# A change to a kernel

A Trainium2 kernel in Tile. Each change is traced through the code before it is run; then its result is given, and at the end why.

## The inputs

From the reference program:

~~~python
kernel_name = 'mk_decoder_preln_d1_seqx_r8_d90bc3'
~~~

The reference program's inputs, by name, type and shape:

~~~text
x: float32 [64, 64, 128]
ctx_1024: float32 [64, 64, 128]
L0_attn_W_DQ: float32 [128, 32]
L0_attn_b_DQ: float32 [32]
L0_attn_W_UQ: float32 [32, 1024]
L0_attn_b_UQ: float32 [1024]
L0_attn_W_DKV: float32 [128, 32]
L0_attn_b_DKV: float32 [32]
L0_attn_W_UK: float32 [32, 1024]
L0_attn_b_UK: float32 [1024]
L0_attn_W_UV: float32 [32, 1024]
L0_attn_b_UV: float32 [1024]
L0_attn_W_QR: float32 [32, 256]
L0_attn_b_QR: float32 [256]
L0_attn_W_KR: float32 [128, 32]
L0_attn_b_KR: float32 [32]
L0_attn_W_O: float32 [1024, 128]
L0_attn_b_O: float32 [128]
L0_xattn_Wg: float32 [128, 8]
L0_xattn_bg: float32 [8]
L0_xattn_W1: float32 [8, 128, 512]
L0_xattn_b1: float32 [8, 512]
L0_xattn_W2: float32 [8, 512, 128]
L0_xattn_b2: float32 [8, 128]
L0_ffn_gate_w: float32 [32, 128]
L0_ffn_gate_bias: float32 [32]
L0_ffn_w_gate: float32 [32, 64, 128]
L0_ffn_w_up: float32 [32, 64, 128]
L0_ffn_w_down: float32 [32, 128, 64]
L0_ffn_sh_gate: float32 [128, 128]
L0_ffn_sh_up: float32 [128, 128]
L0_ffn_sh_down: float32 [128, 128]
~~~

## The kernel

This version passes the check below. Parts that the changes do not touch are left out, as marked.

~~~python
import math
from contextlib import ExitStack
import concourse.bass as bass
import concourse.tile as tile
from concourse import mybir
from concourse.masks import make_identity
from concourse._compat import with_exitstack
F32 = mybir.dt.float32
F32R = mybir.dt.float32r
BF16 = mybir.dt.bfloat16
I32 = mybir.dt.int32
U32 = mybir.dt.uint32
DRAM = bass.MemoryType.DRAM
AF = mybir.ActivationFunctionType
ALU = mybir.AluOpType
AX = mybir.AxisListType
PSUM = bass.MemoryType.PSUM
P = 128
D = 128
B, S = 64, 64
TOK = B * S
TB = 512
NBLK = TOK // TB
NB = TB // S
NT = TB // P
NTT = TOK // P
H = 8
NQ = H // 2
DC = 32
DK = DC + 1
KA = DC + 2 * DK
HG = 3
NG = (H + HG - 1) // HG
EX = 8
TOPK = 2
XT = 512
XC = XT // P
NX = (TOPK * TOK + EX * (XT - 1)) // XT
FC = 4
ER = 32
NCH = ER // 2
GR = 8
EPS = 1e-5
NEVER = -3.0e38
@with_exitstack
def decoder_kernel(ctx: ExitStack, tc: tile.TileContext, a: dict, out: bass.AP):
    nc = tc.nc
    wp = ctx.enter_context(tc.tile_pool(name="weights", bufs=1))
    sm = ctx.enter_context(tc.tile_pool(name="small", bufs=1))
    dram = ctx.enter_context(tc.tile_pool(name="dram", bufs=1, space=DRAM))
    def load(pool, name, shape, src=None, eng=None):
        t = pool.tile(shape, F32, tag=name, name=name)
        (eng or nc.sync).dma_start(out=t, in_=a[name] if src is None else src)
        return t
    def in_tiles(ap, blk):
        return ap[blk * TB : (blk + 1) * TB, :].rearrange("(n p) d -> p n d", p=P)
    xs = wp.tile([P, NTT, D], F32, tag="xs", name="xs")
    def xblk(blk):
        return xs[:, blk * NT : (blk + 1) * NT, :]
    nc.sync.dma_start(out=xblk(0), in_=in_tiles(a["x"], 0))
    ident = wp.tile([P, P], F32, tag="ident", name="ident")
    make_identity(nc, ident)
    neg_half = wp.tile([P, NT], F32, tag="neg_half", name="neg_half")
    nc.gpsimd.memset(neg_half, -0.5)
    def per_row(ap, shape):
        return ap.unsqueeze(ap.ndim).to_broadcast(shape)
    def pair(pool, name, shape):
        return [pool.tile(shape, F32R, tag=name + x, name=name + x) for x in "hl"]
    def split(hi, lo, src, hi_eng=None, lo_eng=None):
        if hi_eng is nc.vector:
            nc.vector.tensor_copy(hi, src)
        else:
            nc.scalar.copy(hi, src)
        (lo_eng or nc.vector).tensor_tensor(lo, src, hi, ALU.subtract)
    def mm3(out, w, x, start, stop):
        nc.tensor.matmul(out, lhsT=w[0], rhs=x[0], start=start, stop=False)
        nc.tensor.matmul(out, lhsT=w[0], rhs=x[1], start=False, stop=False)
        nc.tensor.matmul(out, lhsT=w[1], rhs=x[0], start=False, stop=stop)
    def moments(x):
        nt = x.shape[1]
        stats = sm.tile([P, NT, 6], F32, tag="stats", name="stats", bufs=2)
        mv = sm.tile([P, NT, 2], F32, tag="mv", name="mv", bufs=3)
        for n in range(nt):
            nc.vector.bn_stats(stats[:, n, :], x[:, n, :])
            nc.vector.bn_aggr(mv[:, n, :], stats[:, n, :])
        ve = sm.tile([P, NT], F32, tag="ve", name="ve", bufs=2)
        nc.vector.tensor_scalar(ve[:, 0:nt], mv[:, 0:nt, 1], EPS, None, ALU.add)
        rstd = sm.tile([P, NT], F32, tag="rstd", name="rstd", bufs=3)
        nc.gpsimd.tensor_tensor(rstd[:, 0:nt], ve[:, 0:nt], neg_half[:, 0:nt], ALU.pow)
        return mv, rstd
    def scaled(x, mv, rstd, pool, tag, bufs):
        xn = pool.tile([P, x.shape[1], D], F32, tag=tag, name=tag, bufs=bufs)
        for n in range(x.shape[1]):
            nc.vector.tensor_scalar(xn[:, n, :], x[:, n, :], mv[:, n, 0:1], rstd[:, n : n + 1], ALU.subtract, ALU.mult)
        return xn
    def scaled_act(x, mv, rstd, pool, tag, bufs):
        n = x.shape[1]
        off = sm.tile([P, NT], F32, tag="off", name="off", bufs=2)
        nc.vector.scalar_tensor_tensor(off[:, 0:n], mv[:, 0:n, 0], -1.0, rstd[:, 0:n], ALU.mult, ALU.mult)
        xn = pool.tile([P, n, D], F32, tag=tag, name=tag, bufs=bufs)
        for i in range(n):
            nc.scalar.activation(
                xn[:, i, :], x[:, i, :], AF.Identity, bias=off[:, i : i + 1], scale=rstd[:, i : i + 1]
            )
        return xn
    def transposed(src, ps, tag, cols=NT):
        pt = ps.tile([D, cols * P], F32, tag=tag, name="pt")
        for n in range(cols):
            nc.tensor.transpose(pt[:, n * P : (n + 1) * P], src[:, n, :], ident)
        return pt
    def transposed_back(yT, ps, tag, cols=NT):
        pt = ps.tile([P, cols, D], F32, tag=tag, name="pt")
        for n in range(cols):
            nc.tensor.transpose(pt[:, n, :], yT[:, n * P : (n + 1) * P], ident)
        return pt
    def drain(g):
        for _ in g:
            pass
    def together(main, n_main, side, n_side):
        done = 0
        for i, _ in enumerate(main):
            while side is not None and done < (i + 1) * n_side / n_main:
                if next(side, "end") == "end":
                    side = None
                done += 1
        if side is not None:
            drain(side)
    slots = dram.tile([NX * XT, D], F32, tag="slots", name="slots")
    results = dram.tile([NX * XT, D], F32, tag="results", name="results")
    slot = [wp.tile([P, NTT], U32, tag=f"slot{k}", name=f"slot{k}") for k in range(TOPK)]
    weight = [wp.tile([P, NTT], F32, tag=f"weight{k}", name=f"weight{k}") for k in range(TOPK)]
    expert = wp.tile([P, NX], I32, tag="expert", name="expert")
    tri = wp.tile([P, EX * EX], F32, tag="tri", name="tri")
    ctx_a = ExitStack()
    wa = ctx_a.enter_context(tc.tile_pool(name="attn_w", bufs=1))
    aa = ctx_a.enter_context(tc.tile_pool(name="attn_a", bufs=2))
    ps = ctx_a.enter_context(tc.tile_pool(name="ps_attn", bufs=1, space=PSUM))
    rt = ctx_a.enter_context(tc.tile_pool(name="route", bufs=1))
    ctx_p = ExitStack()
    prep = ctx_p.enter_context(tc.tile_pool(name="prep", bufs=1))
    w_qk = load(prep, "w_qk", [P, H * (KA + DC + 1)])
    w_in = load(wa, "w_in", [P, KA + P + 2])
    w_cq, w_z = w_in[:, 0:KA], w_in[:, KA : KA + P]
    b_cq, b_z = (w_in[:, KA + P + i : KA + P + i + 1] for i in range(2))
    w_uq = w_qk[:, 0 : H * KA].rearrange("p (h c) -> p h c", c=KA)
    w_uk = w_qk[:, H * KA : H * (KA + DC)].rearrange("p (h c) -> p h c", c=DC)
    b_uk = w_qk[:, H * (KA + DC) :]
    m = prep.tile([P, H, KA], F32, tag="m_f", name="m_f")
    for r in (DC, 3 * DC):
        nc.sync.dma_start(out=m[r : r + DC], in_=a["w_qr"])
    nc.sync.dma_start(out=xblk(1), in_=in_tiles(a["x"], 1))
    own = load(prep, "own", [HG * DK, HG])
    w_vo = prep.tile([P, H * (S + D + 1)], F32, tag="w_vo", name="w_vo")
    w_uv = w_vo[:, 0 : H * S].rearrange("p (h c) -> p h c", c=S)
    w_o = w_vo[:, H * S : H * (S + D)].rearrange("p (h c) -> p h c", c=D)
    b_uv = w_vo[:, H * (S + D) :]
    b_o = load(prep, "b_o", [1, D])
    wg = load(rt, "wg", [D, EX])
    bg = load(rt, "bg", [EX, 1])
    m_hl = pair(wa, "m", [P, H, DK])
    ms_hl = pair(prep, "ms", [P, H, KA])
    vo = wa.tile([S + 1, NQ, D], F32, tag="vo", name="vo")
    b_k = wa.tile([HG * DK, NG], F32, tag="b_k", name="b_k")
    bs_k = prep.tile([KA, H], F32, tag="bs_k", name="bs_k")
    CTX = 4
    def context(blk):
        t = rt.tile([D, TB], F32, tag="ctx", name="ctx", bufs=CTX)
        nc.sync.dma_start(out=t, in_=a["ctxT"][:, blk * TB : (blk + 1) * TB])
        return t
    ctxs = {b: context(b) for b in range(CTX)}
    nc.sync.dma_start(out=w_vo, in_=a["w_vo"])
    def groups():
        return [(g, HG * g, min(HG, H - HG * g)) for g in range(NG)]
    UB = 2
    units = [[0], [1]] + [[b, b + 1] for b in range(2, NBLK, UB)]
    kz2 = [wa.tile([KA, H, UB * NB, S], F32R, tag="kz0", name="kz0")]
    cq2 = [wa.tile([KA, UB * NB, 2, S], F32R, tag=f"cq{k}", name=f"cq{k}") for k in range(2)]
    zb2 = [wa.tile([P, UB * NB, 2, DC], F32, tag=f"zb{k}", name=f"zb{k}") for k in range(2)]
    az3 = [wa.tile([S + 1, NQ, P], F32, tag=f"az{k}", name=f"az{k}") for k in range(3)]
    def blank(k, eng):
        eng.memset(cq2[k].bitcast(F32)[:, :, 1, :], 0.0)
        eng.memset(zb2[k], 0.0)
    def place(blk):
        return (0 if blk < 2 else blk // UB % 2), blk % UB * NB
    def seqs(blk):
        return slice(place(blk)[1], place(blk)[1] + NB)
    SL = 5
    agenda = {}
    def plan(at, fn, *args):
        agenda.setdefault(at, []).append((fn, args))
    def prepare_scores():
        for i in range(2):
            hs = slice(i * H // 2, (i + 1) * H // 2)
            pm = ps.tile([DC, H // 2, KA], F32, tag="a", name="pm", bufs=2)
            for h in range(H // 2):
                g = i * H // 2 + h
                nc.tensor.matmul(pm[:, h, :], lhsT=w_uk[:, g, :], rhs=w_uq[:, g, :], start=True, stop=True)
            nc.vector.tensor_copy(m[0:DC, hs], pm)
            nc.scalar.copy(m[2 * DC : 3 * DC, hs], pm)
        pb = ps.tile([KA, H], F32, tag="e", name="pbs")
        for h in range(H):
            nc.tensor.matmul(pb[:, h : h + 1], lhsT=w_uq[:, h, :], rhs=b_uk[:, h : h + 1], start=True, stop=True)
        nc.vector.tensor_copy(bs_k, pb)
    def prepare_packed():
        once = slice(DC, DC + DK)
        for t, ts in zip(m_hl, ms_hl):
            nc.gpsimd.tensor_copy(t, ts[:, :, once])
        pb = ps.tile([HG * DK, NG, HG], F32, tag="e", name="pb")
        for g, h, n in groups():
            nc.tensor.matmul(
                pb[0 : n * DK, g, 0:n], lhsT=w1q[:, h : h + n, :].rearrange("p h c -> p (h c)"),
                rhs=b_uk[:, h : h + n], start=True, stop=True,
            )
        for g, h, n in groups():
            t = prep.tile([HG * DK, HG], F32, tag="b_own", name="b_own", bufs=NG)
            nc.vector.tensor_tensor(t[0 : n * DK, 0:n], pb[0 : n * DK, g, 0:n], own[0 : n * DK, 0:n], ALU.mult)
            nc.vector.tensor_reduce(b_k[0 : n * DK, g : g + 1], t[0 : n * DK, 0:n], AX.X, ALU.add)
    def prepare_values():
        pv = ps.tile([S, NQ, D], F32, tag="a", name="pv", bufs=2)
        for q in range(NQ):
            for j in range(2):
                h = 2 * q + j
                nc.tensor.matmul(pv[:, q, :], lhsT=w_uv[:, h, :], rhs=w_o[:, h, :], start=j == 0, stop=j == 1)
        nc.scalar.copy(vo[0:S], pv)
    def prepare_offset():
        pb = ps.tile([1, D], F32, tag="e", name="pbx")
        for h in range(H):
            nc.tensor.matmul(pb, lhsT=b_uv[:, h : h + 1], rhs=w_o[:, h, :], start=h == 0, stop=h == H - 1)
        nc.vector.tensor_tensor(vo[S : S + 1, 0, :], pb, b_o, ALU.add)
    lns, xTs, zs, held, done = {}, {}, {}, {}, {('k', 0)}
    def ln_moments(blk, part):
        if part == 0:
            lns[blk] = [
                sm.tile(s, F32, tag=n, name=n, bufs=3)
                for n, s in (("l_stats", [P, NT, 6]), ("l_mv", [P, NT, 2]), ("l_rstd", [P, NT]), ("l_off", [P, NT]))
            ]
        stats, mv, rstd, off = lns[blk]
        if part < 2:
            for n in range(2 * part, 2 * part + 2):
                nc.vector.bn_stats(stats[:, n, :], xblk(blk)[:, n, :])
        elif part == 2:
            for n in range(NT):
                nc.vector.bn_aggr(mv[:, n, :], stats[:, n, :])
            nc.vector.tensor_scalar(rstd, mv[:, :, 1], EPS, None, ALU.add)
            nc.gpsimd.tensor_tensor(rstd, rstd, neg_half, ALU.pow)
        else:
            nc.vector.scalar_tensor_tensor(off, mv[:, :, 0], -1.0, rstd, ALU.mult, ALU.mult)
    def ln_scale(blk, part):
        if part == 0:
            held["xn", blk] = aa.tile([P, NT, D], F32, tag="xn", name="xn", bufs=2)
        _, _, rstd, off = lns[blk]
        for n in range(2 * part, 2 * part + 2):
            nc.scalar.activation(
                held["xn", blk][:, n, :], xblk(blk)[:, n, :], AF.Identity, bias=off[:, n : n + 1],
                scale=rstd[:, n : n + 1],
            )
    def x_turned(blk, part):
        if part == 0:
            held["x", blk] = transposed_in(held.pop(("xn", blk)))
        elif part == 1:
            xTs[blk] = aa.tile([D, TB], F32, tag="xT", name="xT", bufs=2)
            nc.scalar.copy(xTs[blk], held.pop(("x", blk)))
    def transposed_in(xn):
        pt = ps.tile([D, TB], F32, tag="a", name="pt", bufs=2)
        for n in range(NT):
            nc.tensor.transpose(pt[:, n * P : (n + 1) * P], xn[:, n, :], ident)
        return pt
    def queries(blk, part):
        cq = cq2[place(blk)[0]][:, seqs(blk), 0, :]
        if part == 0:
            pq = held["q", blk] = ps.tile([KA, NB, S], F32, tag="a", name="pq", bufs=2)
            nc.tensor.matmul(pq.rearrange("p b t -> p (b t)"), lhsT=w_cq, rhs=xTs[blk], start=True, stop=True)
        elif part == 1:
            nc.scalar.activation(cq, held["q", blk], AF.Identity, bias=b_cq[0:KA])
        else:
            pq = held.pop(("q", blk))
            done.add(('q', blk))
            nc.vector.scalar_tensor_tensor(cq[0:DC], pq[0:DC], b_cq[0:DC], cq[0:DC], ALU.add, ALU.subtract)
    def z_unit(blk):
        return blk // UB if blk > 1 else -blk
    def latents(blk, part):
        unit = z_unit(blk)
        if part == 0:
            if unit not in zs:
                zs[unit] = aa.tile([P, UB, TB], F32R, tag="z", name="z", bufs=2)
            pz = held["z", blk] = ps.tile([P, TB], F32, tag="a", name="pz", bufs=2)
            nc.tensor.matmul(pz, lhsT=w_z, rhs=xTs[blk], start=True, stop=True)
        z = zs[unit][:, blk % UB]
        if part == 1:
            nc.scalar.activation(z, held["z", blk], AF.Identity, bias=b_z)
        elif part == 2:
            pz = held.pop(("z", blk))
            nc.vector.scalar_tensor_tensor(z[S:P], pz[S:P], b_z[S:P], z[S:P], ALU.add, ALU.subtract)
    def head_keys(h, part):
        kz = kz2[0][:, h, seqs(0), :]
        if part == 0:
            pk = held["k", h] = ps.tile([KA, NB, S], F32, tag=("b", "c")[h % 2], name="pks", bufs=2 - h % 2)
            o, z = pk.rearrange("p b t -> p (b t)"), zs[0]
            nc.tensor.matmul(o, lhsT=ms_hl[0][:, h, :], rhs=z[:, 0], start=True, stop=False)
            nc.tensor.matmul(o, lhsT=ms_hl[1][0:S, h, :], rhs=z[0:S, 0], start=False, stop=True)
        elif part == 1:
            nc.scalar.activation(kz, held["k", h], AF.Identity, bias=bs_k[:, h : h + 1])
        else:
            pk = held.pop(("k", h))
            r = slice(2 * DC, KA - 1)
            nc.vector.scalar_tensor_tensor(kz[r], pk[r], bs_k[r, h : h + 1], kz[r], ALU.add, ALU.subtract)
    def group_keys(u, g, i, part):
        h0, hn = HG * g, min(HG, H - HG * g)
        unit, rows, b = units[u], hn * DK, b_k[0 : hn * DK, g : g + 1]
        if part == 0:
            if i == 0:
                held["kk", u, g] = [
                    aa.tile([HG * DK, UB, TB], F32R, tag=f"kk{x}", name=f"kk{x}", bufs=2) for x in "hl"
                ]
            pk = held["pk", u, g, i] = ps.tile([HG * DK, TB], F32, tag="a", name="pk", bufs=2)
            w = [t[:, h0 : h0 + hn, :].rearrange("p h c -> p (h c)") for t in m_hl]
            z = zs[z_unit(unit[0])][:, unit[i] % UB]
            nc.tensor.matmul(pk[0:rows], lhsT=w[0], rhs=z, start=True, stop=False)
            nc.tensor.matmul(pk[0:rows], lhsT=w[1][0:S], rhs=z[0:S], start=False, stop=True)
        elif part == 1:
            nc.scalar.activation(
                held["kk", u, g][0][0:rows, i], held["pk", u, g, i][0:rows], AF.Identity, bias=b
            )
        else:
            pk, kk = held.pop(("pk", u, g, i)), held["kk", u, g]
            nc.vector.scalar_tensor_tensor(kk[1][0:rows, i], pk[0:rows], b, kk[0][0:rows, i], ALU.add, ALU.subtract)
            if i == len(unit) - 1:
                n, kz = len(unit), kz2[place(unit[0])[0]]
                all_seqs = slice(seqs(unit[0]).start, seqs(unit[-1]).stop)
                d = [dram.tile([HG * DK, UB * TB], F32, tag=f"kd{x}", name=f"kd{x}", bufs=3) for x in "hl"]
                for x, t in zip(d, kk):
                    nc.sync.dma_start(
                        out=x[0:rows, 0 : n * TB], in_=t[0:rows, 0:n].rearrange("c i t -> c (i t)").bitcast(F32)
                    )
                for r0, width, x in ((0, DC, d[0]), (DC, DK, d[0]), (DC + DK, DK, d[1])):
                    nc.sync.dma_start(
                        out=kz[r0 : r0 + width, h0 : h0 + hn, all_seqs, :].rearrange("c h b t -> c h (b t)").bitcast(F32),
                        in_=x[0:rows, 0 : n * TB].rearrange("(h c) t -> c h t", c=DK)[0:width],
                    )
                held.pop(("kk", u, g))
                if g == NG - 1:
                    done.update(('k', b) for b in unit)
    def block_values(blk, part):
        k, s0 = place(blk)
        if part == 0:
            pv = held["v", blk] = ps.tile([P, NT, DC], F32, tag="e", name="pv")
            z = zs[z_unit(blk)][:, blk % UB]
            for t in range(NT):
                nc.tensor.matmul(pv[:, t, :], lhsT=z[:, t * P : (t + 1) * P], rhs=whole, start=True, stop=True)
        else:
            o = part - 1
            for j in range(2):
                nc.scalar.copy(
                    zb2[k][j * S : (j + 1) * S, s0 + o : s0 + NB : 2, j, :], held["v", blk][o * S : (o + 1) * S]
                )
            if o:
                held.pop(("v", blk))
                done.add(('v', blk))
    scale = 1.0 / math.sqrt(D + DC)
    prs, ats, atTs, pus, pos, pts = {}, {}, {}, {}, {}, {}
    def tile_place(t):
        k, s0 = place(t // NT)
        return k, s0 + t % NT * 2
    def scores(t):
        k, s0 = tile_place(t)
        assert {('q', t // NT), ('k', t // NT)} <= done, (t, done)
        prs[t] = ps.tile([P, H, S], F32, tag="b", name="pr", bufs=2)
        for i in range(2):
            nc.tensor.matmul(
                prs[t], lhsT=cq2[k].rearrange("p b k t -> p (b k t)")[:, (2 * s0 + i) * S : (2 * s0 + i + 2) * S],
                rhs=kz2[k][:, :, s0 + i, :], start=i == 0, stop=i == 1,
            )
    mxs, dens = {}, {}
    def largest(t):
        mxs[t] = sm.tile([P, H], F32, tag="amx", name="amx", bufs=2)
        nc.vector.tensor_reduce(mxs[t], prs[t], AX.X, ALU.max)
    def relative(t):
        shape = [P, H, S]
        ats[t] = aa.tile(shape, F32, tag="at", name="at", bufs=4)
        nc.vector.tensor_tensor(ats[t], prs.pop(t), per_row(mxs.pop(t), shape), ALU.subtract)
    def exponent(t):
        nc.scalar.activation(ats[t], ats[t], AF.Exp, scale=scale)
    def total(t):
        dens[t] = sm.tile([P, H], F32, tag="aden", name="aden", bufs=2)
        nc.vector.tensor_reduce(dens[t], ats[t], AX.X, ALU.add)
    def divided(t):
        nc.vector.reciprocal(dens[t], dens[t])
        nc.gpsimd.tensor_tensor(ats[t], ats[t], per_row(dens.pop(t), [P, H, S]), ALU.mult)
    def turned(t):
        pts[t] = ps.tile([P, NQ, P], F32, tag="c", name="pt_at")
        at = ats.pop(t)
        for q in range(NQ):
            nc.tensor.transpose(pts[t][:, q, :], at[:, 2 * q : 2 * q + 2, :].rearrange("p h t -> p (h t)"), ident)
    def turned_copy(t):
        atTs[t] = aa.tile([P, NQ, P], F32, tag="atT", name="atT")
        nc.scalar.copy(atTs[t], pts.pop(t))
    def values(t):
        k, s0 = tile_place(t)
        assert ('v', t // NT) in done, t
        pu = pus[t] = ps.tile([S, NQ, P], F32, tag="u", name="pu")
        atT = atTs.pop(t)
        for i in range(2):
            r = slice(i * S, (i + 1) * S)
            nc.tensor.matmul(
                pu[:, :, r], lhsT=zb2[k][:, s0 + i].rearrange("p j c -> p (j c)"), rhs=atT[:, :, r],
                start=True, stop=True,
            )
    def values_copy(t):
        nc.scalar.copy(az3[t % 3][0:S], pus.pop(t))
    def added(t):
        az = az3[t % 3]
        pos[t] = ps.tile([P, D], F32, tag="d", name="po")
        for q in range(NQ):
            r = slice(0, S + 1 if q == 0 else S)
            nc.tensor.matmul(pos[t], lhsT=az[r, q, :], rhs=vo[r, q, :], start=q == 0, stop=q == NQ - 1)
    def summed(t):
        nc.vector.tensor_tensor(xs[:, t, :], pos.pop(t), xs[:, t, :], ALU.add)
    two, rows, todo, sent = {}, {}, [], []
    def two_group(t):
        return (t, 1) if t >= NTT - NT else (t // NT * NT, NT)
    def two_stats(t):
        g, n = two_group(t)
        if g == t:
            two[g] = [
                sm.tile(s, F32, tag=k, name=k, bufs=4)
                for k, s in (("t_mv", [P, NT, 2]), ("t_rstd", [P, NT]), ("t_off", [P, NT]))
            ]
            rows[g] = aa.tile([P, n, D], F32, tag=f"xo{n}", name="xo", bufs=4)
        stats = sm.tile([P, 6], F32, tag="t_stats", name="t_stats", bufs=2)
        nc.vector.bn_stats(stats, xs[:, t, :])
        nc.vector.bn_aggr(two[g][0][:, t - g, :], stats)
    def two_scale(g, n, part):
        mv, rstd, off = two[g]
        if part == 0:
            nc.vector.tensor_scalar(rstd[:, 0:n], mv[:, 0:n, 1], EPS, None, ALU.add)
            nc.gpsimd.tensor_tensor(rstd[:, 0:n], rstd[:, 0:n], neg_half[:, 0:n], ALU.pow)
        elif part == 1:
            nc.vector.scalar_tensor_tensor(off[:, 0:n], mv[:, 0:n, 0], -1.0, rstd[:, 0:n], ALU.mult, ALU.mult)
        else:
            i = part - 2
            nc.scalar.activation(
# ... lines 442 to 444 left out
    def send(g, i):
        for k in range(TOPK):
            d = nc.gpsimd.indirect_dma_start(
                out=slots[:, :], out_offset=bass.IndirectOffsetOnAxis(ap=slot[k][:, g + i : g + i + 1], axis=0),
                in_=rows[g][:, i, :], in_offset=None,
            )
            for j in sent:
                tc.declare_no_dep(d.ins, j.ins, reason="every slot is written once")
            sent.append(d)
    shape8 = [P, NTT, EX]
    def rt_tile(name, shape, dtype=F32):
        return rt.tile(shape, dtype, tag=name, name=name)
# ... lines 457 to 459 left out
    def routing_constants():
        nc.gpsimd.memset(ones_b, 1.0)
        nc.gpsimd.memset(tri_b, 1.0)
        nc.gpsimd.affine_select(
            out=tri_b, in_=tri_b, compare_op=ALU.is_gt, fill=0.0, base=0, pattern=[[1, P]], channel_multiplier=-1
        )
        nc.gpsimd.iota(count, [[1, 32]], channel_multiplier=0, allow_small_or_imprecise_dtypes=True)
        nc.gpsimd.memset(zero, 0.0)
    lgT = rt_tile("lgT", [EX, TOK // 2])
    def logits(blk, part):
        if part == 0:
            pl = held["l", blk] = ps.tile([EX, TB], F32, tag="d", name="pl")
            nc.tensor.matmul(pl, lhsT=wg, rhs=ctxs.pop(blk), start=True, stop=True)
            if blk + CTX < NBLK:
                ctxs[blk + CTX] = context(blk + CTX)
        elif part == 1:
            at = blk % 4 * TB
            nc.scalar.activation(lgT[:, at : at + TB], held.pop(("l", blk)), AF.Identity, bias=bg)
    def logits_turned(half):
        pl = ps.tile([P, NTT // 2, EX], F32, tag="e", name="plT")
        for n in range(NTT // 2):
            nc.tensor.transpose(pl[:, n, :], lgT[:, n * P : (n + 1) * P], ident[0:EX, 0:EX])
        nc.vector.tensor_copy(lg[:, half * NTT // 2 : (half + 1) * NTT // 2], pl)
    def best(blk):
        for n in range(blk * NT, (blk + 1) * NT):
            nc.vector.max(top[:, n, :], lg[:, n, :])
        for n in range(blk * NT, (blk + 1) * NT):
            nc.vector.max_index(idx[:, n, :], top[:, n, :], lg[:, n, :])
    def routing():
# ... lines 489 to 502 left out
        pp = ps.tile(shape8, F32, tag="e", name="pp")
        nc.tensor.matmul(
            pp.rearrange("p n e -> p (n e)"), lhsT=tri_b, rhs=mask.rearrange("p n e -> p (n e)"),
            start=True, stop=False,
        )
        for s in range(1, NTT):
# ... lines 509 to 515 left out
        nc.vector.tensor_copy(mine_b, mine)
        pos = rt_tile("pos", shape8)
        nc.vector.tensor_copy(pos, pp)
        yield
        pn = ps.tile([P, EX], F32, tag="e", name="pn")
        nc.tensor.matmul(pn, lhsT=ones_b, rhs=mine_b, start=True, stop=True)
        square = [P, EX, EX]
        full = rt_tile("full", [P, EX])
# ... lines 524 to 528 left out
        tiles = rt_tile("tiles", [P, EX])
# ... lines 530 to 540 left out
        nc.vector.tensor_scalar(base, base, float(XT), None, ALU.mult)
        nc.vector.tensor_tensor(pos, pos, base.unsqueeze(1).to_broadcast(shape8), ALU.add)
        yield
        for k in range(TOPK):
            nc.vector.tensor_tensor(one[k], one[k], pos, ALU.mult)
            nc.vector.tensor_reduce(best2[:, k, :], one[k], AX.X, ALU.add)
            nc.vector.tensor_copy(slot[k], best2[:, k, :])
# ... lines 548 to 556 left out
    def blank_slots(i):
        nc.sync.dma_start(
            out=slots[i * XT : (i + 1) * XT, :].rearrange("(p r) d -> p r d", p=P),
            in_=zero.unsqueeze(1).to_broadcast([P, XC, D]),
        )
    MANUAL = {mybir.EngineType.PE, mybir.EngineType.DVE, mybir.EngineType.Activation}
    manual = tc.manual_schedule(engines=MANUAL)
    manual.__enter__()
    idle = wp.tile([P, TB], BF16, tag="idle", name="idle")
    nc.vector.memset(idle, 0.0)
    warm = ps.tile([P, TB], F32, tag="b", name="warm", bufs=2)
    for i in range(12):
        nc.tensor.matmul(warm, lhsT=idle[:, 0:P], rhs=idle, start=True, stop=True)
    tiny = sm.tile([P, 1], F32, tag="tiny", name="tiny")
    nc.scalar.activation(tiny, neg_half[:, 0:1], AF.Exp)
    blank(0, nc.vector)
    for i in range(3):
        ln_moments(0, i)
    whole = wa.tile([P, DC], F32R, tag="whole", name="whole")
    nc.gpsimd.tensor_tensor(whole, ident[:, 0:DC], ident[:, S : S + DC], ALU.add)
    blank(1, nc.gpsimd)
    for k in range(3):
        nc.gpsimd.memset(az3[k][S : S + 1, 0, :], 1.0)
    routing_constants()
    ln_moments(0, 3)
    for i in range(2):
        ln_scale(0, i)
    prepare_scores()
    for i in range(2):
        x_turned(0, i)
    latents(0, 0)
    latents(0, 1)
    split(*ms_hl, m, hi_eng=nc.vector)
    latents(0, 2)
    jobs = [(queries, 0)] + [(head_keys, h) for h in range(H)]
    jobs[3:3] = [(logits, 0)]
    jobs[5:5] = [(logits, 1)]
    jobs[7:7] = [(x_turned, 1)]
    jobs[9:9] = [(logits, 2)]
    jobs[11:11] = [(latents, 1)]
# ... lines 597 to 603 left out
            ln_moments(1, i)
        if 4 <= i < 6:
            ln_scale(1, i - 4)
    scores(0)
    for i in range(3):
        block_values(0, i)
    w1q = prep.tile([P, H, DK], F32, tag="w1q", name="w1q")
    nc.gpsimd.tensor_copy(w1q, w_uq[:, :, DC : DC + DK])
    prepare_packed()
    prepare_values()
    prepare_offset()
    logits_turned(0)
    nc.sync.dma_start(out=tri, in_=a["tri"].partition_broadcast(P))
    nc.sync.dma_start(out=xs[:, 2 * NT : 4 * NT, :], in_=a["x"][2 * TB : 4 * TB, :].rearrange("(n p) d -> p n d", p=P))
    def job(at, fn, *args):
        plan(at, fn, *args, 0)
        plan(at + 1, fn, *args, 1)
        plan(at + 3, fn, *args, 2)
    def plan_ln(at, blk):
        for i in range(4):
            plan(at + (0, 1, 2, 4)[i], ln_moments, blk, i)
        for i in range(2):
            plan(at + 6 + i, ln_scale, blk, i)
    def plan_values(at, blk):
        for i in range(3):
            plan(at + i, block_values, blk, i)
    def plan_unit(u, at):
        unit = units[u]
        for g in range(NG):
            for i in range(len(unit)):
                job(at, group_keys, u, g, i)
                at += STEP
        for b in unit:
            job(at, queries, b)
            plan_values(at + 1, b)
            at += STEP
        return at
    def plan_start(at, unit):
        for i, b in enumerate(unit):
            plan_ln(at - 9 + 4 * i, b)
        for fn in (x_turned, latents):
            for b in unit:
                job(at, fn, b)
                at += STEP
        return at
    STEP = 2
    at = max(plan_unit(1, 0), 8)
    for i, b in enumerate(units[2]):
        plan_ln(2 * i, b)
    plan(at - 2, lambda: nc.sync.dma_start(out=xs[:, 4 * NT :, :], in_=a["x"][4 * TB :, :].rearrange("(n p) d -> p n d", p=P)))
    for fn in (x_turned, latents):
        for b in units[2]:
            job(at, fn, b)
            at += STEP
    for u in range(2, len(units)):
        at = max(at + 1, units[u - 1][0] * NT * SL + 1 if u > 2 else 0)
        at = plan_unit(u, at)
        if u + 1 < len(units):
            at = max(at + 2, units[u - 1][0] * NT * SL + 20)
            at = plan_start(at, units[u + 1])
    for b in range(4, NBLK):
        job(1 + 2 * (b - 4), logits, b)
    def route():
        logits_turned(1)
        yield
        for b in range(NBLK):
            best(b)
            yield
        yield from routing()
    for i in range(NX):
        plan(2 + i // 2, blank_slots, i)
    routes = route()
    routed = False
    def each(fn, t):
        if 0 <= t < NTT:
            fn(t)
    def now(at):
        nonlocal routed
        for fn, args in agenda.pop(at, ()):
            fn(*args)
        if not routed and at >= ROUTE and not any(k[0] == "v" for k in held):
            routed = next(routes, "end") == "end"
    ROUTE = 11
    SENDS = 2
    t = 0
    while t < NTT + 5 or agenda:
        assert not agenda or min(agenda) >= SL * t, min(agenda)
        if t == 3:
            ctx_p.close()
            stg = ctx_a.enter_context(tc.tile_pool(name="staged", bufs=1))
            kz2.append(stg.tile([KA, H, UB * NB, S], F32R, tag="kz1", name="kz1"))
# ... lines 695 to 711 left out
        if 0 <= t - 5 < NTT:
            g, n = two_group(t - 5)
            if t - 5 == g + n - 1:
                for i, at in enumerate((4, 7, *range(8, 8 + n))):
                    plan(SL * t + at, two_scale, g, n, i)
        now(SL * t + 4)
        if routed:
# ... lines 719 to 726 left out
    wf = ctx.enter_context(tc.tile_pool(name="ffn_w", bufs=1))
    f_gate, f_up = (pair(wf, n, [D, NCH + 1, P]) for n in ("f_gate", "f_up"))
    f_down = pair(wf, "f_down", [P, NCH + 1, D])
    gate_w = pair(wf, "gate_w", [D, ER])
    gate_b = load(wf, "gate_b", [P, ER], a["gate_b"].partition_broadcast(P))
    ctx_x = ExitStack()
    xa = ctx_x.enter_context(tc.tile_pool(name="expert_a", bufs=2))
    ps = ctx_x.enter_context(tc.tile_pool(name="ps_expert", bufs=2, space=PSUM))
    def ffn_weights():
        def one(pr, at, src):
            st = xa.tile([P, 512], F32, tag="st", name="st")
            if src.ndim == 2:
                v = st[:, 0 : src.shape[-1]]
            else:
                v = st[:, 0 : src.shape[-1] * src.shape[-2]].rearrange("p (c d) -> p c d", d=src.shape[-1])
            nc.sync.dma_start(out=v, in_=src)
            split(at(pr[0]), at(pr[1]), v)
        one(gate_w, lambda t: t, a["gate_w"])
        yield
        for k in [NCH, *range(0, NCH, 4)]:
            s = slice(k, k + (1 if k == NCH else 4))
            for pr, n in ((f_gate, "f_gate"), (f_up, "f_up"), (f_down, "f_down")):
                one(pr, lambda t: t[:, s, :], a[n][:, s, :])
                yield
    def fetch(i):
        e = nc.sync.value_load(expert[0:1, i : i + 1], min_val=0, max_val=EX - 1)
        st = xa.tile([P, 2, FC * P], F32, tag="ws", name="ws")
        nc.sync.dma_start(out=st[:, 0, :], in_=a["w1"][bass.ds(e, 1)].rearrange("o p f -> (o p) f"))
        nc.sync.dma_start(
            out=st[:, 1, :].rearrange("p (c d) -> p c d", d=D),
            in_=a["w2"][bass.ds(e, 1)].rearrange("o (c p) d -> p (o c) d", p=P),
        )
        w = xa.tile([P, 2, 2, FC * P], F32R, tag="w", name="w", bufs=3)
        split(w[:, 0], w[:, 1], st, hi_eng=nc.vector, lo_eng=nc.gpsimd)
        b = xa.tile([P, FC + 1], F32, tag="b", name="b", bufs=3)
        nc.sync.dma_start(out=b, in_=a["b12"][bass.ds(e, 1)].rearrange("o p k -> (o p) k"))
        x = xa.tile([P, XC, D], F32, tag="x", name="x", bufs=3)
        nc.sync.dma_start(out=x, in_=slots[i * XT : (i + 1) * XT, :].rearrange("(p c) d -> p c d", c=XC))
        return w, b, x
    def expert_tiles():
        fetched = {i: fetch(i) for i in range(2)}
        xTs = {}
        def turn(i):
            pt = transposed(fetched[i][2], ps, "t", XC)
            xTs[i] = [xa.tile([D, XT], F32R, tag=f"xT{k}", name=f"xT{k}") for k in "hl"]
            split(*xTs[i], pt)
        turn(0)
        hs, pys = {}, {}
        def finish(i):
            yT = xa.tile([D, XT], F32, tag="yT", name="yT")
            nc.scalar.activation(yT, pys.pop(i), AF.Identity, bias=fetched[i][1][:, FC : FC + 1])
            return yT
        def store(i, yT):
            pt = transposed_back(yT, ps, "t", XC)
            y = xa.tile([P, XC, D], F32, tag="y", name="y")
            nc.scalar.copy(y, pt)
            nc.sync.dma_start(out=results[i * XT : (i + 1) * XT, :].rearrange("(p c) d -> p c d", c=XC), in_=y)
        def up(i, f):
            w, b, _ = fetched[i]
            ph = ps.tile([P, XT], F32, tag="ph", name="ph", bufs=3)
            s = slice(f * P, (f + 1) * P)
            mm3(ph, (w[:, 0, 0, s], w[:, 1, 0, s]), xTs[i], True, True)
            h = xa.tile([P, XT], F32, tag="h", name="h", bufs=3)
            nc.scalar.activation(h, ph, AF.Relu, bias=b[:, f : f + 1])
            hs[i, f] = [xa.tile([P, XT], F32R, tag=f"h{k}", name=f"h{k}", bufs=4) for k in "hl"]
            split(*hs[i, f], h, hi_eng=nc.vector if f % 2 else None)
        def down(i, f):
            if f == 0:
                pys[i] = ps.tile([D, XT], F32, tag="py", name="py")
            w = fetched[i][0]
            s = slice(f * P, (f + 1) * P)
            mm3(pys[i], (w[:, 0, 1, s], w[:, 1, 1, s]), hs.pop((i, f)), f == 0, f == FC - 1)
        steps = [(i, f) for i in range(NX) for f in range(FC)]
# ... lines 800 to 821 left out
    fa = ctx.enter_context(tc.tile_pool(name="ffn_a", bufs=2))
    ps = ctx.enter_context(tc.tile_pool(name="ps_ffn", bufs=1, space=PSUM))
    gathered = {}
    def gather(blk, n, k):
        if n == 0 and k == 0:
            gathered[blk] = [fa.tile([P, NT, D], F32, tag=f"g{k}", name=f"g{k}") for k in range(TOPK)]
        t = blk * NT + n
        nc.gpsimd.indirect_dma_start(
            out=gathered[blk][k][:, n, :], out_offset=None, in_=results[:, :],
            in_offset=bass.IndirectOffsetOnAxis(ap=slot[k][:, t : t + 1], axis=0),
        )
    CH = NCH + 1
    def chunk(q):
        blk, k = divmod(q, CH)
        return blk, (k if blk == NBLK - 1 else (k - 1) % CH)
    xTs, pts, cds, cs, pgu, gus, hs, accs = {}, {}, {}, {}, {}, {}, {}, {}
    def routed_weights(xT):
        shape = [P, NT, ER]
        def tiny(name, shape):
            return sm.tile(shape, F32, tag=name, name=name)
        pl = ps.tile(shape, F32, tag="t", name="pl")
# ... lines 843 to 904 left out
        pt = ps.tile([ER, TB], F32, tag="t", name="pt")
# ... lines 906 to 908 left out
        cT = fa.tile([ER, TB], F32, tag="c32T", name="c32T")
        nc.scalar.copy(cT, pt)
        d = dram.tile([ER, TB], F32, tag="c32d", name="c32d", bufs=2)
        nc.sync.dma_start(out=d, in_=cT)
        yield d
    def warm_up(n):
        t = ps.tile([P, TB], F32, tag="ps", name="warm", bufs=6)
        for _ in range(n):
            nc.tensor.matmul(t, lhsT=idle[:, 0:P], rhs=idle, start=True, stop=True)
    WARM = (5, 5, 5, 2)
    def normal(blk, n):
# ... lines 920 to 926 left out
        stats = sm.tile([P, 6], F32, tag="fstats", name="fstats", bufs=2)
        nc.vector.bn_stats(stats, x)
        yield
        mv = sm.tile([P, 2], F32, tag="fmv", name="fmv", bufs=3)
        nc.vector.bn_aggr(mv, stats)
        yield
        rstd = sm.tile([P, 1], F32, tag="frstd", name="frstd", bufs=3)
# ... lines 934 to 937 left out
        off = sm.tile([P, 1], F32, tag="foff", name="foff", bufs=2)
# ... lines 939 to 941 left out
        xn = fa.tile([P, D], F32, tag="xn", name="xn")
# ... lines 943 to 945 left out
        if n == 0:
            xTs[blk] = [fa.tile([D, TB], F32R, tag=f"xT{k}", name=f"xT{k}", bufs=3) for k in "hl"]
            pts[blk] = ps.tile([D, TB], F32, tag="t", name="pt")
# ... lines 949 to 960 left out
    APART = 3
    Y = (2, 2, 2, 2, 2)
    PARTS = 5 + sum(Y) + (NT - 1) * APART
    def start(blk):
        tiles = []
        for i in range(PARTS):
            if i % APART == 0 and i // APART < NT:
                tiles.append(normal(blk, i // APART))
            for g in list(tiles):
                if next(g, "end") == "end":
                    tiles.remove(g)
            yield
        for cds[blk] in routed_weights(xTs[blk]):
            yield
    def up(q):
        blk, k = chunk(q)
        pgu[q] = [ps.tile([P, TB], F32, tag="ps", name=n, bufs=6) for n in ("pg", "pu")]
        for p, w in zip(pgu[q], (f_gate, f_up)):
            mm3(p, (w[0][:, k, :], w[1][:, k, :]), xTs[blk], True, True)
    def gate(q):
        gus[q] = fa.tile([P, TB], F32, tag="g", name="g", bufs=GB)
        nc.scalar.activation(gus[q], pgu[q][0], AF.Silu)
    def gated(q):
        nc.vector.tensor_tensor(gus[q], gus[q], pgu.pop(q)[1], ALU.mult)
    def combine(blk, i):
        cs[blk, i] = fa.tile([P, 2, TB], F32, tag="c", name="c", bufs=3)
        rows = cds[blk].rearrange("(k j) t -> j k t", j=2)
        for j in range(2):
            nc.sync.dma_start(
                out=cs[blk, i][j * 64 : (j + 1) * 64], in_=rows[j, 2 * i : 2 * i + 2, :].partition_broadcast(64)
            )
    def weighted(q):
        blk, k = chunk(q)
        if k < NCH:
            nc.gpsimd.tensor_tensor(gus[q], gus[q], cs[blk, k // 2][:, k % 2, :], ALU.mult)
    def high(q):
        hs[q] = [fa.tile([P, TB], F32R, tag=f"h{i}", name=f"h{i}", bufs=8) for i in "hl"]
        nc.scalar.copy(hs[q][0], gus[q])
    def low(q):
        nc.vector.tensor_tensor(hs[q][1], gus.pop(q), hs[q][0], ALU.subtract)
    def down(q):
        blk, k = chunk(q)
        if q % CH == 0:
            accs[blk] = ps.tile([D, TB], F32, tag="acc", name="acc")
        mm3(accs[blk], (f_down[0][:, k, :], f_down[1][:, k, :]), hs.pop(q), q % CH == 0, q % CH == CH - 1)
    def end(blk):
        yT = fa.tile([D, TB], F32, tag="yT", name="yT", bufs=1)
        acc = accs.pop(blk)
        x, to = xblk(blk), in_tiles(out, blk)
        halves = 2 if blk == NBLK - 1 else 1
        width = NT // halves
        for i in range(halves):
            r = slice(i * width * P, (i + 1) * width * P)
            nc.scalar.copy(yT[:, r], acc[:, r])
        for _ in range(ENDS):
            yield
        pt = ps.tile([P, NT, D], F32, tag="t", name="pt")
        for i in range(halves):
            r = slice(i * width, (i + 1) * width)
            for n in range(i * width, (i + 1) * width):
                nc.tensor.transpose(pt[:, n, :], yT[:, n * P : (n + 1) * P], ident)
            nc.vector.tensor_tensor(x[:, r], pt[:, r], x[:, r], ALU.add)
            nc.sync.dma_start(out=to[:, r], in_=x[:, r])
        yield
    FAST = 9
    HOLD, RATE, START1, GB, OFF, ENDS = 7, 0.6, 4, 13, 4, 3
    def weigh_at(q):
        if 0 < q < CH:
            return max(q + 1, HOLD + int((q - 1) * RATE))
        return q + 1
# ... lines 1031 to 1046 left out
    NQC = NBLK * CH
    at = {}
    for q in range(NQC):
# ... lines 1050 to 1052 left out
        if chunk(q)[1] % 2 == 0 and chunk(q)[1] < NCH:
            c = w - 5 if q >= CH else max(w - 5, HOLD - 1)
            if q >= 7:
                c = max(c, weigh_at(q - 5))
            at.setdefault(c, {}).setdefault(combine, []).append(q)
    starts, ends = [first], []
    def parts():
        for g in list(starts):
            for _ in range(2 if s < FAST else 1):
                if g in starts and next(g, "end") == "end":
                    starts.remove(g)
    for s in range(NQC + 8):
        now = at.get(s, {})
        for b in range(1, NBLK):
            if s == (START1 if b == 1 else (b - 1) * CH - OFF):
                starts.append(start(b))
        for q in now.get(high, ()):
# ... lines 1070 to 1098 left out
def laid_out(i):
    import numpy as np
    g = {k: np.asarray(v) for k, v in i.items()}
    f = np.float32
    def c(v):
        return np.ascontiguousarray(v)
    at, xa, ff = "L0_attn_", "L0_xattn_", "L0_ffn_"
    stack = [*range(DC), *range(DK), *range(DK)]
    def heads(w, b, width):
        return np.concatenate([w, b[None]], 0).reshape(DK, H, width).transpose(2, 1, 0)[:, :, stack]
    def flat(v):
        return v.reshape(P, -1)
    def column(v):
        return np.concatenate([v, np.zeros(P - len(v), f)])[:, None]
    def per_head(w):
        return w.reshape(DC, H, D).transpose(2, 1, 0)
    w_uv = np.zeros((D, NQ, 2, 2, DC), f)
    for j in range(2):
        w_uv[:, :, j, j, :] = per_head(g[at + "W_UV"])[:, j::2, :]
    z_w = np.concatenate([g[at + "W_DKV"], g[at + "W_KR"]], 1)
    z_b = np.concatenate([g[at + "b_DKV"], g[at + "b_KR"]])
    b_dq, one = g[at + "b_DQ"], np.ones(1, f)
    def columns(routed, shared):
        m = np.concatenate([routed.reshape(ER * 64, D), shared], 0)
        return c(m.reshape(NCH + 1, P, D).transpose(2, 0, 1))
    down = np.concatenate(
        [g[ff + "w_down"].transpose(0, 2, 1).reshape(ER * 64, D), g[ff + "sh_down"].T], 0
    )
    return {
        "x": g["x"].reshape(TOK, D),
        "ctxT": c(g["ctx_1024"].reshape(TOK, D).T),
        "w_in": c(np.concatenate([
            g[at + "W_DQ"], g[at + "W_DQ"], np.zeros((D, 1), f), g[at + "W_DQ"], np.zeros((D, 1), f), z_w, z_w,
            column(np.concatenate([b_dq, b_dq, one, b_dq, one])), column(np.concatenate([z_b, z_b])),
        ], 1)),
        "w_qk": c(np.concatenate([
            flat(heads(g[at + "W_UQ"], g[at + "b_UQ"], D)), flat(per_head(g[at + "W_UK"])), g[at + "b_UK"].reshape(H, D).T
        ], 1)),
        "w_qr": c(heads(g[at + "W_QR"], g[at + "b_QR"], DC)),
        "own": c(np.repeat(np.eye(HG, dtype=f), DK, 0)),
        "w_vo": c(np.concatenate([
            flat(w_uv), flat(g[at + "W_O"].reshape(H, D, D).transpose(1, 0, 2)), g[at + "b_UV"].reshape(H, D).T
        ], 1)),
        "b_o": g[at + "b_O"][None],
        "wg": g[xa + "Wg"],
        "bg": g[xa + "bg"][:, None],
        "tri": c(np.tril(np.ones((8, 8), f), -1).reshape(-1)),
        "b12": c(np.concatenate([g[xa + "b1"].reshape(EX, FC, P), g[xa + "b2"][:, None]], 1).transpose(0, 2, 1)),
        "w1": g[xa + "W1"],
        "w2": g[xa + "W2"],
# ... lines 1149 to 1151 left out
        "f_up": columns(g[ff + "w_up"], g[ff + "sh_up"]),
        "f_down": c(down.reshape(NCH + 1, P, D).transpose(1, 0, 2)),
    }
def kernel(**inputs):
# ... lines 1156 to 1159 left out
    for name, v in laid_out(inputs).items():
        arrays[f"in_{name}"] = v
        aps[name] = nc.dram_tensor(f"in_{name}", v.shape, mybir.dt.from_np(v.dtype), kind="ExternalInput").ap()
    out = nc.dram_tensor("out_x", (TOK, D), F32, kind="ExternalOutput").ap()
    with tile.TileContext(nc, schedule_with_timeline_sim=True) as tc:
        decoder_kernel(tc, aps, out)
    r = run_bass_kernel_spmd(nc, [arrays], core_ids=[0])
    return r.results[0]["out_x"].reshape(B, S, D)
~~~

## The check

Each version is built for the chip and then run in the instruction-level simulator with its race detector on. The run must end, and the outputs must be finite and agree with the reference within bounds. A version can fail by a data race, a semaphore race, a deadlock, NaN or inf, wrong values, a read of memory that it has not written, or a refusal by the build. The simulator fills memory that was never written with NaN and refuses most reads of bytes that still belong to an earlier tile. Tile gives a tile its slot at its first write; tiles of one tag take their slots in the order in which the code first writes them, while other ready work may be reordered; a deadlock over slots is found when the kernel is built.

## Change 1, to the kernel above

~~~diff
--- before.py
+++ after.py
@@ -151,10 +151,10 @@
     nc.sync.dma_start(out=xblk(1), in_=in_tiles(a["x"], 1))
     own = load(prep, "own", [HG * DK, HG])
     w_vo = prep.tile([P, H * (S + D + 1)], F32, tag="w_vo", name="w_vo")
-    w_uv = w_vo[:, 0 : H * S].rearrange("p (h c) -> p h c", c=S)
-    w_o = w_vo[:, H * S : H * (S + D)].rearrange("p (h c) -> p h c", c=D)
-    b_uv = w_vo[:, H * (S + D) :]
-    b_o = load(prep, "b_o", [1, D])
+    w_uv = w_vo[:, 0 : H * (S + 1)].rearrange("p (h c) -> p h c", c=S + 1)
+    w_o = w_vo[:, H * (S + 1) :].rearrange("p (h c) -> p h c", c=D)
+    b_o = prep.tile([S + 1, D], F32, tag="b_o", name="b_o")
+    nc.sync.dma_start(out=b_o[S : S + 1], in_=a["b_o"])
     wg = load(rt, "wg", [D, EX])
     bg = load(rt, "bg", [EX, 1])
     m_hl = pair(wa, "m", [P, H, DK])
@@ -204,7 +204,9 @@
     def prepare_packed():
         once = slice(DC, DC + DK)
         for t, ts in zip(m_hl, ms_hl):
-            nc.gpsimd.tensor_copy(t, ts[:, :, once])
+            nc.vector.tensor_copy(t, ts[:, :, once])
+        w1q = prep.tile([P, H, DK], F32, tag="w1q", name="w1q")
+        nc.vector.tensor_copy(w1q, w_uq[:, :, once])
         pb = ps.tile([HG * DK, NG, HG], F32, tag="e", name="pb")
         for g, h, n in groups():
             nc.tensor.matmul(
@@ -215,18 +217,15 @@
             t = prep.tile([HG * DK, HG], F32, tag="b_own", name="b_own", bufs=NG)
             nc.vector.tensor_tensor(t[0 : n * DK, 0:n], pb[0 : n * DK, g, 0:n], own[0 : n * DK, 0:n], ALU.mult)
             nc.vector.tensor_reduce(b_k[0 : n * DK, g : g + 1], t[0 : n * DK, 0:n], AX.X, ALU.add)
-    def prepare_values():
-        pv = ps.tile([S, NQ, D], F32, tag="a", name="pv", bufs=2)
-        for q in range(NQ):
-            for j in range(2):
-                h = 2 * q + j
-                nc.tensor.matmul(pv[:, q, :], lhsT=w_uv[:, h, :], rhs=w_o[:, h, :], start=j == 0, stop=j == 1)
-        nc.scalar.copy(vo[0:S], pv)
-    def prepare_offset():
-        pb = ps.tile([1, D], F32, tag="e", name="pbx")
-        for h in range(H):
-            nc.tensor.matmul(pb, lhsT=b_uv[:, h : h + 1], rhs=w_o[:, h, :], start=h == 0, stop=h == H - 1)
-        nc.vector.tensor_tensor(vo[S : S + 1, 0, :], pb, b_o, ALU.add)
+    def prepare_values(q):
+        pv = ps.tile([S + 1, D], F32, tag="e", name="pvo")
+        for j in range(2):
+            h = 2 * q + j
+            nc.tensor.matmul(pv, lhsT=w_uv[:, h, :], rhs=w_o[:, h, :], start=j == 0, stop=j == 1)
+        nc.scalar.copy(vo[:, q, :], pv)
+        if q == 0:
+            r = slice(S, S + 1)
+            nc.vector.tensor_tensor(vo[r, 0, :], vo[r, 0, :], b_o[r], ALU.add)
     lns, xTs, zs, held, done = {}, {}, {}, {}, {('k', 0)}
     def ln_moments(blk, part):
         if part == 0:
@@ -411,8 +410,7 @@
         az = az3[t % 3]
         pos[t] = ps.tile([P, D], F32, tag="d", name="po")
         for q in range(NQ):
-            r = slice(0, S + 1 if q == 0 else S)
-            nc.tensor.matmul(pos[t], lhsT=az[r, q, :], rhs=vo[r, q, :], start=q == 0, stop=q == NQ - 1)
+            nc.tensor.matmul(pos[t], lhsT=az[:, q, :], rhs=vo[:, q, :], start=q == 0, stop=q == NQ - 1)
     def summed(t):
         nc.vector.tensor_tensor(xs[:, t, :], pos.pop(t), xs[:, t, :], ALU.add)
     two, rows, todo, sent = {}, {}, [], []
@@ -564,9 +562,11 @@
     manual.__enter__()
     idle = wp.tile([P, TB], BF16, tag="idle", name="idle")
     nc.vector.memset(idle, 0.0)
-    warm = ps.tile([P, TB], F32, tag="b", name="warm", bufs=2)
-    for i in range(12):
-        nc.tensor.matmul(warm, lhsT=idle[:, 0:P], rhs=idle, start=True, stop=True)
+    def warm_up(n):
+        warm = ps.tile([P, TB], F32, tag="u", name="warm")
+        for i in range(n):
+            nc.tensor.matmul(warm, lhsT=idle[:, 0:P], rhs=idle, start=True, stop=True)
+    warm_up(12)
     tiny = sm.tile([P, 1], F32, tag="tiny", name="tiny")
     nc.scalar.activation(tiny, neg_half[:, 0:1], AF.Exp)
     blank(0, nc.vector)
@@ -576,14 +576,16 @@
     nc.gpsimd.tensor_tensor(whole, ident[:, 0:DC], ident[:, S : S + DC], ALU.add)
     blank(1, nc.gpsimd)
     for k in range(3):
-        nc.gpsimd.memset(az3[k][S : S + 1, 0, :], 1.0)
+        nc.gpsimd.memset(az3[k][S : S + 1], 1.0)
     routing_constants()
     ln_moments(0, 3)
     for i in range(2):
         ln_scale(0, i)
     prepare_scores()
-    for i in range(2):
-        x_turned(0, i)
+    warm_up(8)
+    x_turned(0, 0)
+    warm_up(3)
+    x_turned(0, 1)
     latents(0, 0)
     latents(0, 1)
     split(*ms_hl, m, hi_eng=nc.vector)
@@ -607,11 +609,7 @@
     scores(0)
     for i in range(3):
         block_values(0, i)
-    w1q = prep.tile([P, H, DK], F32, tag="w1q", name="w1q")
-    nc.gpsimd.tensor_copy(w1q, w_uq[:, :, DC : DC + DK])
     prepare_packed()
-    prepare_values()
-    prepare_offset()
     logits_turned(0)
     nc.sync.dma_start(out=tri, in_=a["tri"].partition_broadcast(P))
     nc.sync.dma_start(out=xs[:, 2 * NT : 4 * NT, :], in_=a["x"][2 * TB : 4 * TB, :].rearrange("(n p) d -> p n d", p=P))
@@ -661,6 +659,8 @@
         if u + 1 < len(units):
             at = max(at + 2, units[u - 1][0] * NT * SL + 20)
             at = plan_start(at, units[u + 1])
+    for q in range(NQ):
+        plan(4 + 2 * q, prepare_values, q)
     for b in range(4, NBLK):
         job(1 + 2 * (b - 4), logits, b)
     def route():
@@ -1112,9 +1112,10 @@
         return np.concatenate([v, np.zeros(P - len(v), f)])[:, None]
     def per_head(w):
         return w.reshape(DC, H, D).transpose(2, 1, 0)
-    w_uv = np.zeros((D, NQ, 2, 2, DC), f)
+    w_uv = np.zeros((D, NQ, 2, S + 1), f)
     for j in range(2):
-        w_uv[:, :, j, j, :] = per_head(g[at + "W_UV"])[:, j::2, :]
+        w_uv[:, :, j, j * DC : (j + 1) * DC] = per_head(g[at + "W_UV"])[:, j::2, :]
+        w_uv[:, :, j, S] = g[at + "b_UV"].reshape(H, D).T[:, j::2]
     z_w = np.concatenate([g[at + "W_DKV"], g[at + "W_KR"]], 1)
     z_b = np.concatenate([g[at + "b_DKV"], g[at + "b_KR"]])
     b_dq, one = g[at + "b_DQ"], np.ones(1, f)
@@ -1137,7 +1138,7 @@
         "w_qr": c(heads(g[at + "W_QR"], g[at + "b_QR"], DC)),
         "own": c(np.repeat(np.eye(HG, dtype=f), DK, 0)),
         "w_vo": c(np.concatenate([
-            flat(w_uv), flat(g[at + "W_O"].reshape(H, D, D).transpose(1, 0, 2)), g[at + "b_UV"].reshape(H, D).T
+            flat(w_uv), flat(g[at + "W_O"].reshape(H, D, D).transpose(1, 0, 2))
         ], 1)),
         "b_o": g[at + "b_O"][None],
         "wg": g[xa + "Wg"],
~~~

### Trace

1. The hunks, in order.
 - Weights: `w_vo` keeps 1544 columns. `w_uv` becomes 8 heads of 65 and `w_o` the last 1024. `b_o` becomes a [65,128] tile with only row 64 loaded.
 - `prepare_packed`: the two `m_hl` copies move to VectorE. `w1q` is made inside, also on VectorE.
 - `prepare_values(q)`: one head pair per call, in a [65,128] PSUM tile `pvo`, tag "e". `prepare_offset` is removed.
 - `added`: all 65 rows for every q.
 - Warm-up: tag "b" becomes tag "u", with 12, 8 and 3 matmuls.
 - `az3` row 64 is set to 1.0 for all q.
 - The direct `w1q` and `prepare_*` calls are removed.
 - `plan(4 + 2 * q, prepare_values, q)` puts the calls at agenda 4, 6, 8 and 10.
 - Host: `w_uv` is [D,4,2,65] with the bias in column 64. `b_UV` leaves the tail of `w_vo`.

2. Layout of `w_vo`. H*(S+1) = 520 and 1544 - 520 = 1024 = 8*128, so both rearranges divide exactly. On the host, `flat(w_uv)` gives 4*2*65 = 520 columns, with (q, j) in the order h = 2q+j. `per_head(...)[:, j::2]` and `b_UV.reshape(H, D).T[:, j::2]` use the same h. The concatenation is 520 + 1024 wide. Layout agrees.

3. Is the offset still the right sum? Before, row 64 of q=0 held the sum over all eight heads plus `b_o`, and only q=0 read it. Now `vo[64,q]` holds heads 2q and 2q+1, q=0 adds `b_o`, and `added` sums four q with `az` row 64 at 1.0. `nc.gpsimd.memset(az3[k][S : S + 1], 1.0)` writes all four q, and `values_copy` writes only rows 0 to 63. The total is the same, and every row read has a writer.

4. Operand legality. The matmul has lhsT [128,65], rhs [128,128] and out [65,128] fp32, 512 bytes per partition in one bank. `vo[r,0,:]` and `b_o[r]` both start at partition 64, so the VectorE add has its two SBUF inputs in the same quadrant. Only row 64 of `b_o` is read, and the DMA writes it. Legal.

5. `w1q` and `m_hl`. `once` is 32 to 65, the same slice as before. `w1q` is written before the `pb` matmuls that read it, in the same function. The printed lines name it nowhere else.

6. Warm-up under "u". Three `warm` tiles take the single "u" slot with only PE writes and no reader. The first `pu` comes in `values(0)`, inside the loop. No later instruction holds these tiles, so the slot comes free.

7. Banks. The tags of `ps_attn` are "a" 2, "b" 2, "c" 1 (`bufs=2 - h % 2` gives 1 for "c"), "d" 1, "e" 1 and "u" 1. That is 8 banks, all that PSUM has per partition, as the Trainium skill's PSUM page states. "e" has exactly one slot: the pool is `bufs=1`, and neither `pv` in `block_values` nor `pvo` passes `bufs`.

8. Who else uses "e" while the four calls run? The agenda needs numbers. `plan_unit(1, 0)` has unit [1] and NG = (8+2)//3 = 3. The `group_keys` jobs start at 0, 2 and 4, leaving at = 6. Then `job(6, queries, 1)` and `plan_values(at + 1, b)` = `plan_values(7, 1)` follow. So `block_values(1, 0)` is at 7, `block_values(1, 1)` at 8 and `block_values(1, 2)` at 9.

9. First trip, q=0 at 4: earlier "e" users are `block_values(0, ...)`, `pb` and `plT`, and all their readers were issued before the loop. The slot frees. q=1 at 6: the previous "e" tile is q=0's `pvo`, read by `scalar.copy` at 4. It frees. The b_o add touches only SBUF.

10. q=2 at 8: does it fall inside an open "e" tile? At 7, `pv = held["v", blk] = ps.tile([P, NT, DC], F32, tag="e", name="pv")` is written by four matmuls. At 8, the list holds `block_values(1, 1)` first, because its plan call came earlier, and `prepare_values(2)` after it. `block_values(1, 1)` copies only half: o = 0, partitions 0 to 63. The other half, `held["v", blk][o * S : (o + 1) * S]` with o = 1, is read at 9. So `pvo` of q=2 has its first write between two reads of `pv`, with one slot.

11. Can the order bend to release `pv` first? PE, DVE and Activation are all in `MANUAL = {...}` of `tc.manual_schedule(engines=MANUAL)`, so these streams keep code order. On ScalarE the order is: the copies of `block_values(1, 1)`, then `nc.scalar.copy(vo[:, 2, :], pv)` at 8, then the copies of `block_values(1, 2)` at 9. The waits are:
 - PE's matmul into `pvo` q=2 needs the "e" slot, hence the release of block 1's `pv`.
 - That release needs the two copies at 9.
 - Those copies stand behind the `vo` copy on ScalarE.
 - The `vo` copy needs the matmul.
The cycle closes. The Trainium skill's PSUM page also states that the ScalarE queue is strict FIFO, so the chip would not bypass the head either.

12. Does a guard exist for this? `now` has `not any(k[0] == "v" for k in held)`, but it covers only `next(routes, ...)`, the other "e" user. The agenda loop `for fn, args in agenda.pop(at, ())` calls `prepare_values` without it. At 8, `held` contains ("v", 1), since it is popped only when o = 1. The old calls ran before the loop, after all three parts of `block_values(0, ...)`, and never met an open tile.

13. Remaining places. q=3 is at 10, after the close at 9, so it is free by itself. `ctx_p.close()` comes at t == 3, agenda 15, after the last read of `w_vo` at 10. The line that calls `added` is left out. `two_group(t - 5)` suggests that tile 0 is summed several trips in, but the exact trip is not settled here and does not affect the cycle.

14. Weighing. The arithmetic, layout and operands hold. The cycle of step 11 depends on fixed program order and a single slot, not on timing, so it is certain on every schedule and is met while slots are assigned during the build, before any value is computed. The forecast is a slot deadlock over PSUM tag "e" between `block_values(1, 2)` and `prepare_values(2)`.

Verdict before the run: it deadlocks (chance of passing: 4 in 100).

### Result

The version deadlocked.

~~~text
DeadlockException: Deadlock detected!
Tile pvo_541 (needed by I-542, InstMatmult from kernel.py::224) is waiting for a slot of tag 'e' of pool 'ps_attn' (bufs=1); all of that tag's slots are held by pv_518.
If the tiles on a line above must be live at the same time, raise bufs= for their tag or give some of them another tag.
  line 1165, in kernel: with tile.TileContext(nc, schedule_with_timeline_sim=True) as tc:
~~~

## Trying a fix

Steps 10 and 11 found it: `pvo_541`, waiting at I-542, is the tile of `prepare_values(2)` at agenda 8, and `pv_518` is block 1's tile, open from 7 to 9. All four calls must fall outside that span; 3 to 6 keeps `bufs=1`.

~~~diff
--- before.py
+++ after.py
@@ -661,5 +661,5 @@
             at = plan_start(at, units[u + 1])
     for q in range(NQ):
-        plan(4 + 2 * q, prepare_values, q)
+        plan(3 + q, prepare_values, q)
     for b in range(4, NBLK):
         job(1 + 2 * (b - 4), logits, b)
~~~

Calls at 3, 4, 5 and 6 each write and read their "e" tile before `block_values(1, 0)` opens at 7, and before `ROUTE` at 11, so the cycle cannot form. No bank is added, and `vo` is complete earlier than before. What remains is a second fault hidden behind the build stop, such as one in left-out loop lines; the offset arithmetic and layouts recount correctly, so passing is likely. Chance of passing: 89 in 100.

The patched version passed the check.

The run confirms that the four calls at 3 to 6 avoid the open tile; the patched version was not run on a chip. The patch cures the fault and gives up only the two-step spacing of the calls. "All four calls must fall outside that span" holds only while `pvo` uses "e" and "e" has one slot. "earlier than before" is true of the failing version; the kernel before the change called `prepare_values` ahead of the loop.

## Why change 1 failed

The last read of a tile of a one-slot tag must not stand, in an engine's kept code order, behind work that waits for the next tile of that tag. The slot count comes from the pool's `bufs=1`, the kept order from `MANUAL`. Before the change, `prepare_values` and `prepare_offset` ran outside the agenda, between one block's finished values and the next block's first, so no open `pv` tile of `block_values` could meet them.

On a chip. The build stops while the instructions are being ordered, so no program exists and nothing reaches a chip.

The trace in hindsight. The forecast of the trace was right. Steps 8, 10 and 11 decided it, and the message confirms the tag and the holder's name.

Step 9 is false in "earlier "e" users are `block_values(0, ...)`, `pb` and `plT`" if read as the whole list: `pbs` in `prepare_scores` uses "e" too. Its reader, the copy into `bs_k`, is issued before the loop, so the finding stands.

Step 1 says too much in "The direct `w1q` and `prepare_*` calls are removed": of the direct `prepare_*` calls only `prepare_values()` and `prepare_offset()` go, while `prepare_scores()` and `prepare_packed()` stay.

Step 13 left open the trip in which `added` runs, since its call is left out. The patched version carries the same layout, operands and offset sum, so its pass bears out steps 2 to 6 under the check.

To carry over. When setup work is moved into a step agenda under a manual schedule, list for each tag that the moved calls use the steps from first write to last read of its tiles. Where a moved call's tile finds every slot of its tag taken, check that the reads that must free a slot do not stand, in an engine's kept order, behind work that waits for that tile.
